# Host-side patch layout for the token embedding of a fused ViT block (tokens, attention, second attention and top-2 MoE)

A Trainium2 kernel in raw Bass, reviewed for correctness before it was run.

## The reference

~~~python
import numpy as np
import jax
import jax.numpy as jnp
def _softmax(x, axis=-1):
    return jax.nn.softmax(x, axis=axis)
def _gelu(x):
    return jax.nn.gelu(x, approximate=True)
def _silu(x):
    return jax.nn.silu(x)
def _sigmoid(x):
    return jax.nn.sigmoid(x)
def _layernorm(x, axis=-1, eps=1e-05):
    m = jnp.mean(x, axis=axis, keepdims=True)
    v = jnp.var(x, axis=axis, keepdims=True)
    return (x - m) / jnp.sqrt(v + eps)
def _scatter_add(tgt, idx, src, axis=0):
    return tgt.at[idx].add(src)
def _segment_sum(src, seg, n):
    return jax.ops.segment_sum(src, seg, n)
kernel_name = 'mk_vit_tower_d1_tok_img768_r4_faa3a1'
def setup_inputs(seed: int=0):
    np.random.seed(seed)
    _w = jnp.asarray
    def _rec_inputs():
        import jax
        import jax.numpy as jnp
        _rk = jax.random.key(seed)
        x = -1.80045e-05 + 0.999906 * jax.random.normal(jax.random.fold_in(_rk, 1), (64, 3, 96, 96), jnp.float32)
        return x
    x = _rec_inputs()
    def _L0_tok_setup():
        import jax, jax.numpy as jnp
        import numpy as np
        IMAGE_SIZE = 96
        PATCH = 16
        CHANNELS = 3
        TOKEN_DIM = 192
        NUM_PATCHES = (IMAGE_SIZE // PATCH) ** 2
        PATCH_DIM = CHANNELS * PATCH * PATCH
        N_TOKENS = NUM_PATCHES + 1
        def _fixed_pos_embedding(n_tokens, dim):
            i = np.arange(n_tokens, dtype=np.float32)[:, None]
            j = np.arange(dim, dtype=np.float32)[None, :]
            j_even = np.where(j % 2 == 0, j, j - 1)
            angle = i / np.power(10000.0, j_even / dim)
            tab = np.where(j % 2 == 0, np.sin(angle), np.cos(angle)).astype(np.float32)
            return jnp.asarray(tab)
        def _make_patches(image):
            B, C, H, Wd = image.shape
            p = PATCH
            hp, wp = (H // p, Wd // p)
            x = image.reshape(B, C, hp, p, wp, p)
            x = x.transpose(0, 1, 2, 4, 3, 5)
            return x.reshape(B, hp * wp, C * p * p)
        key = jax.random.key(seed)
        k_img, k_w, k_b, k_cls = jax.random.split(key, 4)
        image = jax.random.normal(k_img, (128, CHANNELS, IMAGE_SIZE, IMAGE_SIZE), dtype=jnp.float32)
        W = jax.random.normal(k_w, (TOKEN_DIM, PATCH_DIM), dtype=jnp.float32) / np.sqrt(PATCH_DIM)
        b = jax.random.normal(k_b, (TOKEN_DIM,), dtype=jnp.float32) * 0.01
        class_token = jax.random.normal(k_cls, (1, TOKEN_DIM), dtype=jnp.float32)
        pos_embedding = _fixed_pos_embedding(N_TOKENS, TOKEN_DIM)
        return {'image': image, 'W': W, 'b': b, 'class_token': class_token, 'pos_embedding': pos_embedding}
    _L0_tok_all = _L0_tok_setup()
    _L0_tok_in = {k: v for k, v in _L0_tok_all.items() if k in ('W', 'b', 'class_token', 'pos_embedding')}
    del _L0_tok_all
    def _L0_attn_setup():
        import jax, jax.numpy as jnp
        import numpy as np
        N_HEADS = 12
        HIDDEN = 192
        HEAD_DIM = HIDDEN // N_HEADS
        B, S = (4, 512)
        key = jax.random.key(seed)
        ks = jax.random.split(key, 7)
        bound = 1.0 / np.sqrt(HIDDEN)
        inputs = jax.random.normal(ks[0], (B, S, HIDDEN), dtype=jnp.float32)
        Wq = jax.random.uniform(ks[1], (HIDDEN, HIDDEN), jnp.float32, -bound, bound)
        bq = jax.random.uniform(ks[2], (HIDDEN,), jnp.float32, -bound, bound)
        Wk = jax.random.uniform(ks[3], (HIDDEN, HIDDEN), jnp.float32, -bound, bound)
        bk = jax.random.uniform(ks[4], (HIDDEN,), jnp.float32, -bound, bound)
        Wv = jax.random.uniform(ks[5], (HIDDEN, HIDDEN), jnp.float32, -bound, bound)
        bv = jax.random.uniform(ks[6], (HIDDEN,), jnp.float32, -bound, bound)
        return {'inputs': inputs, 'Wq': Wq, 'bq': bq, 'Wk': Wk, 'bk': bk, 'Wv': Wv, 'bv': bv}
    _L0_attn_all = _L0_attn_setup()
    _L0_attn_in = {k: v for k, v in _L0_attn_all.items() if k in ('Wq', 'bq', 'Wk', 'bk', 'Wv', 'bv')}
    del _L0_attn_all
    def _L0_ffn_setup():
        import jax, jax.numpy as jnp
        import numpy as np
        DIM = 192
        HEADS = 12
        EXPERTS = 8
        HID = 768
        TOP_K = 2
        LN_EPS = 1e-05
        def _layer_norm(x, g, b):
            mu = x.mean(-1, keepdims=True)
            var = ((x - mu) ** 2).mean(-1, keepdims=True)
            return (x - mu) * jax.lax.rsqrt(var + LN_EPS) * g + b
        def _attention(x, qkv_w, qkv_b, proj_w, proj_b):
            B, N, C = x.shape
            hd = C // HEADS
            qkv = (x @ qkv_w + qkv_b).reshape(B, N, 3, HEADS, hd).transpose(2, 0, 3, 1, 4)
            q, k, v = (qkv[0], qkv[1], qkv[2])
            attn = jax.nn.softmax(jnp.einsum('bhnd,bhmd->bhnm', q, k) * hd ** (-0.5), axis=-1)
            o = jnp.einsum('bhnm,bhmd->bhnd', attn, v).transpose(0, 2, 1, 3).reshape(B, N, C)
            return o @ proj_w + proj_b
        def _moe_mlp(xn, gate_w, w1, b1, w2, b2):
            T = xn.shape[0]
            logits = xn @ gate_w
            top_logits, top_idx = jax.lax.top_k(logits, TOP_K)
            top_gates = jax.nn.softmax(top_logits, axis=-1)
            gates = jnp.zeros((T, EXPERTS), xn.dtype).at[jnp.arange(T)[:, None], top_idx].set(top_gates)
            h = jax.nn.gelu(jnp.einsum('td,edh->teh', xn, w1) + b1, approximate=False)
            y = jnp.einsum('teh,ehd->ted', h, w2) + b2
            return jnp.einsum('ted,te->td', y, gates)
        key = jax.random.key(seed)
        ks = jax.random.split(key, 16)
        s = 0.02
        return {'x': jax.random.normal(ks[0], (8, 196, DIM), jnp.float32), 'ln1_g': jnp.ones((DIM,), jnp.float32), 'ln1_b': jnp.zeros((DIM,), jnp.float32), 'qkv_w': jax.random.normal(ks[1], (DIM, 3 * DIM), jnp.float32) * s, 'qkv_b': jnp.zeros((3 * DIM,), jnp.float32), 'proj_w': jax.random.normal(ks[2], (DIM, DIM), jnp.float32) * s, 'proj_b': jnp.zeros((DIM,), jnp.float32), 'ln2_g': jnp.ones((DIM,), jnp.float32), 'ln2_b': jnp.zeros((DIM,), jnp.float32), 'gate_w': jax.random.normal(ks[3], (DIM, EXPERTS), jnp.float32) * s, 'w1': jax.random.normal(ks[4], (EXPERTS, DIM, HID), jnp.float32) * s, 'b1': jnp.zeros((EXPERTS, HID), jnp.float32), 'w2': jax.random.normal(ks[5], (EXPERTS, HID, DIM), jnp.float32) * s, 'b2': jnp.zeros((EXPERTS, DIM), jnp.float32)}
    _L0_ffn_all = _L0_ffn_setup()
    _L0_ffn_in = {k: v for k, v in _L0_ffn_all.items() if k in ('ln1_g', 'ln1_b', 'qkv_w', 'qkv_b', 'proj_w', 'proj_b', 'ln2_g', 'ln2_b', 'gate_w', 'w1', 'b1', 'w2', 'b2')}
    del _L0_ffn_all
    return {'x': x, 'L0_tok_W': _L0_tok_in['W'], 'L0_tok_b': _L0_tok_in['b'], 'L0_tok_class_token': _L0_tok_in['class_token'], 'L0_tok_pos_embedding': _L0_tok_in['pos_embedding'], 'L0_attn_Wq': _L0_attn_in['Wq'], 'L0_attn_bq': _L0_attn_in['bq'], 'L0_attn_Wk': _L0_attn_in['Wk'], 'L0_attn_bk': _L0_attn_in['bk'], 'L0_attn_Wv': _L0_attn_in['Wv'], 'L0_attn_bv': _L0_attn_in['bv'], 'L0_ffn_ln1_g': _L0_ffn_in['ln1_g'], 'L0_ffn_ln1_b': _L0_ffn_in['ln1_b'], 'L0_ffn_qkv_w': _L0_ffn_in['qkv_w'], 'L0_ffn_qkv_b': _L0_ffn_in['qkv_b'], 'L0_ffn_proj_w': _L0_ffn_in['proj_w'], 'L0_ffn_proj_b': _L0_ffn_in['proj_b'], 'L0_ffn_ln2_g': _L0_ffn_in['ln2_g'], 'L0_ffn_ln2_b': _L0_ffn_in['ln2_b'], 'L0_ffn_gate_w': _L0_ffn_in['gate_w'], 'L0_ffn_w1': _L0_ffn_in['w1'], 'L0_ffn_b1': _L0_ffn_in['b1'], 'L0_ffn_w2': _L0_ffn_in['w2'], 'L0_ffn_b2': _L0_ffn_in['b2']}
def reference(x, L0_tok_W, L0_tok_b, L0_tok_class_token, L0_tok_pos_embedding, L0_attn_Wq, L0_attn_bq, L0_attn_Wk, L0_attn_bk, L0_attn_Wv, L0_attn_bv, L0_ffn_ln1_g, L0_ffn_ln1_b, L0_ffn_qkv_w, L0_ffn_qkv_b, L0_ffn_proj_w, L0_ffn_proj_b, L0_ffn_ln2_g, L0_ffn_ln2_b, L0_ffn_gate_w, L0_ffn_w1, L0_ffn_b1, L0_ffn_w2, L0_ffn_b2):
    import jax
    import jax.numpy as jnp
    def _L0_tok_ref(image, W, b, class_token, pos_embedding):
        import jax, jax.numpy as jnp
        import numpy as np
        IMAGE_SIZE = 96
        PATCH = 16
        CHANNELS = 3
        TOKEN_DIM = 192
        NUM_PATCHES = (IMAGE_SIZE // PATCH) ** 2
        PATCH_DIM = CHANNELS * PATCH * PATCH
        N_TOKENS = NUM_PATCHES + 1
        def _fixed_pos_embedding(n_tokens, dim):
            i = np.arange(n_tokens, dtype=np.float32)[:, None]
            j = np.arange(dim, dtype=np.float32)[None, :]
            j_even = np.where(j % 2 == 0, j, j - 1)
            angle = i / np.power(10000.0, j_even / dim)
            tab = np.where(j % 2 == 0, np.sin(angle), np.cos(angle)).astype(np.float32)
            return jnp.asarray(tab)
        def _make_patches(image):
            B, C, H, Wd = image.shape
            p = PATCH
            hp, wp = (H // p, Wd // p)
            x = image.reshape(B, C, hp, p, wp, p)
            x = x.transpose(0, 1, 2, 4, 3, 5)
            return x.reshape(B, hp * wp, C * p * p)
        patches = _make_patches(image)
        tokens = jnp.einsum('bnd,td->bnt', patches, W) + b
        B = tokens.shape[0]
        cls = jnp.broadcast_to(class_token[None, :, :], (B, 1, TOKEN_DIM))
        tokens = jnp.concatenate([cls, tokens], axis=1)
        return tokens + pos_embedding[None, :, :]
    def _L0_attn_ref(inputs, Wq, bq, Wk, bk, Wv, bv):
        import jax, jax.numpy as jnp
        import numpy as np
        N_HEADS = 12
        HIDDEN = 192
        HEAD_DIM = HIDDEN // N_HEADS
        B, S = (4, 512)
        b, s, d = inputs.shape
        h, hd = (N_HEADS, HEAD_DIM)
        def proj(W, bias):
            y = inputs @ W.T + bias
            return y.reshape(b, s, h, hd).transpose(0, 2, 1, 3)
        q = proj(Wq, bq)
        k = proj(Wk, bk)
        v = proj(Wv, bv)
        scale = 1.0 / jnp.sqrt(jnp.asarray(hd, inputs.dtype))
        scores = jnp.einsum('bhqd,bhkd->bhqk', q, k) * scale
        attn = jax.nn.softmax(scores, axis=-1)
        out = jnp.einsum('bhqk,bhkd->bhqd', attn, v)
        return out.transpose(0, 2, 1, 3).reshape(b, s, d)
    def _L0_ffn_ref(x, ln1_g, ln1_b, qkv_w, qkv_b, proj_w, proj_b, ln2_g, ln2_b, gate_w, w1, b1, w2, b2):
        import jax, jax.numpy as jnp
        import numpy as np
        DIM = 192
        HEADS = 12
        EXPERTS = 8
        HID = 768
        TOP_K = 2
        LN_EPS = 1e-05
        def _layer_norm(x, g, b):
            mu = x.mean(-1, keepdims=True)
            var = ((x - mu) ** 2).mean(-1, keepdims=True)
            return (x - mu) * jax.lax.rsqrt(var + LN_EPS) * g + b
        def _attention(x, qkv_w, qkv_b, proj_w, proj_b):
            B, N, C = x.shape
            hd = C // HEADS
            qkv = (x @ qkv_w + qkv_b).reshape(B, N, 3, HEADS, hd).transpose(2, 0, 3, 1, 4)
            q, k, v = (qkv[0], qkv[1], qkv[2])
            attn = jax.nn.softmax(jnp.einsum('bhnd,bhmd->bhnm', q, k) * hd ** (-0.5), axis=-1)
            o = jnp.einsum('bhnm,bhmd->bhnd', attn, v).transpose(0, 2, 1, 3).reshape(B, N, C)
            return o @ proj_w + proj_b
        def _moe_mlp(xn, gate_w, w1, b1, w2, b2):
            T = xn.shape[0]
            logits = xn @ gate_w
            top_logits, top_idx = jax.lax.top_k(logits, TOP_K)
            top_gates = jax.nn.softmax(top_logits, axis=-1)
            gates = jnp.zeros((T, EXPERTS), xn.dtype).at[jnp.arange(T)[:, None], top_idx].set(top_gates)
            h = jax.nn.gelu(jnp.einsum('td,edh->teh', xn, w1) + b1, approximate=False)
            y = jnp.einsum('teh,ehd->ted', h, w2) + b2
            return jnp.einsum('ted,te->td', y, gates)
        B, N, C = x.shape
        x = x + _attention(_layer_norm(x, ln1_g, ln1_b), qkv_w, qkv_b, proj_w, proj_b)
        xn = _layer_norm(x, ln2_g, ln2_b).reshape(B * N, C)
        moe_out = _moe_mlp(xn, gate_w, w1, b1, w2, b2).reshape(B, N, C)
        return x + moe_out
    h = _L0_tok_ref(x, L0_tok_W, L0_tok_b, L0_tok_class_token, L0_tok_pos_embedding)
    h = h + _L0_attn_ref(_layernorm(h, axis=-1), L0_attn_Wq, L0_attn_bq, L0_attn_Wk, L0_attn_bk, L0_attn_Wv, L0_attn_bv)
    h = h + _L0_ffn_ref(_layernorm(h, axis=-1), L0_ffn_ln1_g, L0_ffn_ln1_b, L0_ffn_qkv_w, L0_ffn_qkv_b, L0_ffn_proj_w, L0_ffn_proj_b, L0_ffn_ln2_g, L0_ffn_ln2_b, L0_ffn_gate_w, L0_ffn_w1, L0_ffn_b1, L0_ffn_w2, L0_ffn_b2)
    return h
_drawn_inputs = setup_inputs
def setup_inputs(seed=0):
    import zlib
    import numpy as np
    out = dict(_drawn_inputs(seed))
    spreads = {'L0_ffn_ln1_g': (1.0, 0.6),
     'L0_ffn_ln1_b': (0.0, 0.8),
     'L0_ffn_qkv_b': (0.0, 0.488),
     'L0_ffn_proj_b': (0.0, 0.1),
     'L0_ffn_ln2_g': (1.0, 0.6),
     'L0_ffn_ln2_b': (0.0, 0.667),
     'L0_ffn_b1': (0.0, 0.8),
     'L0_ffn_b2': (0.0, 0.1)}
    factors = {'L0_tok_b': 5.802, 'L0_attn_bq': 25.726, 'L0_attn_bk': 64.0, 'L0_ffn_qkv_w': 3.041}
    for name, (base, spread) in spreads.items():
        noise = np.random.default_rng([zlib.crc32(name.encode()), seed]).standard_normal(out[name].shape)
        drawn = base * np.exp(spread * noise) if base else spread * noise
        out[name] = jnp.asarray(drawn.astype(out[name].dtype))
    for name, factor in factors.items():
        out[name] = (out[name] * factor).astype(out[name].dtype)
    return out
~~~

## The kernel before

This version gave wrong values:

~~~text
output 0 (64, 37, 192): relative error 1.132e+00 (under 2e-2 is asked for); farthest at (16, 2, 159): -6.003011703491211 for 6.331998825073242
~~~

~~~python
import numpy as np
import concourse.bass as bass
from concourse import mybir
from contextlib import ExitStack
IMAGES, CHANNELS, SIDE, PATCH = 64, 3, 96, 16
PER_SIDE = SIDE // PATCH
PATCHES = PER_SIDE * PER_SIDE
TOK = PATCHES + 1
DIM, HEADS = 192, 12
HD = DIM // HEADS
EXPERTS, HID = 8, 768
PIX = CHANNELS * PATCH * PATCH
P = 128
TI = 3
TT = TI * TOK
NT = -(-IMAGES // TI)
TAIL = (IMAGES - (NT - 1) * TI) * TOK
GT = 2
NG = NT // GT
KC = PIX // P
D1 = DIM - P
AUG = D1 + 4
SLOT = 32
SH = P // SLOT
MT = HEADS // SH
VW = HD + 1
BIG = float(2 ** 40)
EPS = 1e-5
RSTD_OPS = 8
HC = HID // P
BT = 2
BLK = BT * TT
NB = NT // BT
def inside(t, off):
    return not isinstance(t, int) or 0 <= t + off < NT
def build(nc, x, pos, tok_b, cls, w_emb, wqk_a, wqk_b, wv_a, wv_b, ln1, ln2, proj, gate, w1, b1, w2, b2,
          ident_in, aug_in, iota_in, out):
    f32 = mybir.dt.float32
    u32 = mybir.dt.uint32
    ALU, ACT, AX = mybir.AluOpType, mybir.ActivationFunctionType, mybir.AxisListType.X
    ctx = ExitStack()
    with ctx:
        def sb(name, shape, dt=f32):
            return ctx.enter_context(nc.sbuf_tensor(name, shape, dt))
        def sem(name):
            return ctx.enter_context(nc.semaphore(name))
        ident = sb("ident", [P, P])
        posb = sb("posb", [TT, DIM])
        bias_cls = sb("bias_cls", [TT, DIM])
        wemb = sb("wemb", [P, KC, DIM])
        wqka = sb("wqka", [P, 2, 2 * MT * P])
        wqkb = sb("wqkb", [AUG, 2, 2 * MT * P])
        wva = sb("wva", [P, 2, HEADS * VW])
        wvb = sb("wvb", [AUG, 2, HEADS * VW])
        lnw = sb("lnw", [P, 2, 4])
        projw = sb("projw", [P, 2, DIM])
        gatew = sb("gatew", [P, 2, EXPERTS])
        b2s = sb("b2s", [AUG, 2, DIM])
        iota = sb("iota", [TT, NT, EXPERTS])
        patches = sb("patches", [P, 2, GT, KC, TT])
        h = sb("h", [TT, NT, DIM])
        xall = sb("xall", [TT, NT, DIM])
        oall = sb("oall", [TT, NT, DIM])
        stats = sb("stats", [TT, 4, NT, 2, 3])
        mean = sb("mean", [TT, 4, NT])
        rstd = sb("rstd", [TT, 4, NT])
        gap = sb("gap", [TT, NT])
        half = sb("half", [TT, NT])
        xn = sb("xn", [TT, 2, DIM])
        xt_a = sb("xt_a", [P, 2, TT])
        xt_b = sb("xt_b", [AUG, 2, TT])
        qx = sb("qx", [P, 2, MT, SH, TT])
        kt = sb("kt", [P, 2, MT, TT])
        vt = sb("vt", [TT, 2, HEADS, VW])
        mx = sb("mx", [TT, MT, P])
        pt = sb("pt", [TT, HEADS, TT])
        rs = sb("rs", [TT, HEADS])
        onorm = sb("onorm", [TT, DIM])
        xnt_a = sb("xnt_a", [P, NT * TT])
        xnt_b = sb("xnt_b", [AUG, NT * TT])
        logits = sb("logits", [TT, NT, EXPERTS])
        first = sb("first", [TT, NT, EXPERTS])
        second = sb("second", [TT, NT, EXPERTS])
        gm = sb("gm", [TT, 4, NT])
        gates = sb("gates", [TT, NT, EXPERTS])
        w1s = sb("w1s", [P, 2, 2, HID])
        w2s = sb("w2s", [P, 2, HC, DIM])
        ht = sb("ht", [P, 1, HC, BLK])
        res = h
        bank = [ctx.enter_context(nc.psum_tensor(f"bank{i}", [P, 512], f32)) for i in range(5)]
        s_ps = ctx.enter_context(nc.psum_tensor("s_ps", [P, 3, 512], f32))
        allbanks = [b[:, :] for b in bank] + [s_ps[:, i, :] for i in range(3)]
        v_ps, q_ps, k_ps, o_ps, m_ps = bank
        consts = sem("consts")
        wemb_in, wqkv_in, late_in = sem("wemb_in"), sem("wqkv_in"), sem("late_in")
        x_in = [sem("x_in0"), sem("x_in1")]
        zeroed, posb_a, posb_ready = sem("zeroed"), sem("posb_a"), sem("posb_ready")
        half_set = sem("half_set")
        em_done, ea_done = sem("em_done"), sem("ea_done")
        block = ctx.enter_context(nc.Block())
        L = [dict((n, sem(f"{n}_{l}")) for n in (
            "stat", "rstd", "xn", "t_done", "xt", "q_done", "k_done", "v_done", "q_ready", "k_ready",
            "v_ready", "s_done", "max", "mt_done", "m_ready", "st_done", "exp", "av", "rec", "nrm", "norm"))
            for l in range(2)]
        x0, xstat, xrstd = sem("x0"), sem("xstat"), sem("xrstd")
        ot_done, ot_ready, pj_done, x2, x2stat, x2rstd, resd = (
            sem(n) for n in ("ot_done", "ot_ready", "pj_done", "x2", "x2stat", "x2rstd", "resd"))
        nn, nt_done, nt_ready, g_done, logits_in, gchain, gdiff, gexp = (
            sem(n) for n in ("nn", "nt_done", "nt_ready", "g_done", "logits_in", "gchain", "gdiff", "gexp"))
        w_in = [sem("w_in0"), sem("w_in1")]
        h_done, gelu, y_done, y_added, stored = (sem(n) for n in ("h_done", "gelu", "y_done", "y_added", "stored"))
        CONSTS = 16 * (1 + 2 * TI + 4)
        @block.sync
        def _(sp):
            def load_group(g, p):
                sp.dma_start(patches[:, p].rearrange("p g c t -> p (g c t)"),
                             x[bass.ds(g, 1), :, :].rearrange("a p n -> (a p) n")).then_inc(x_in[p], 16)
            load_group(0, 0)
            sp.dma_start(ident[:, :], ident_in).then_inc(consts, 16)
            sp.dma_start(wemb[:, :, :], w_emb.rearrange("(c p) d -> p c d", p=P)).then_inc(wemb_in, 16)
            load_group(1, 1)
            for i in range(TI):
                sp.dma_start(posb[i * TOK:(i + 1) * TOK, :], pos).then_inc(consts, 16)
            sp.dma_start(bias_cls[:, :], tok_b).then_inc(posb_a, 16)
            sp.wait_ge(posb_a, 16)
            for i in range(TI):
                sp.dma_start(bias_cls[i * TOK:i * TOK + 1, :], cls).then_inc(consts, 16)
            for i in range(2):
                sp.dma_start(xt_b[D1:AUG, i, :], aug_in[:, 0:TT]).then_inc(consts, 16)
            sp.dma_start(xnt_b[D1:AUG, :], aug_in).then_inc(consts, 16)
            sp.dma_start(iota[:, :, :], iota_in).then_inc(consts, 16)
            sp.dma_start(wqka[:, :, :], wqk_a.rearrange("l p n -> p l n")).then_inc(wqkv_in, 16)
            sp.dma_start(wqkb[:, :, :], wqk_b.rearrange("l p n -> p l n")).then_inc(wqkv_in, 16)
            sp.dma_start(wva[:, :, :], wv_a.rearrange("l p n -> p l n")).then_inc(wqkv_in, 16)
            sp.dma_start(wvb[:, :, :], wv_b.rearrange("l p n -> p l n")).then_inc(wqkv_in, 16)
            sp.dma_start(lnw[:, 0, :], ln1).then_inc(late_in, 16)
            sp.dma_start(lnw[:, 1, :], ln2).then_inc(late_in, 16)
            sp.dma_start(projw[:, 0, :], proj[0:P, :]).then_inc(late_in, 16)
            sp.dma_start(projw[0:D1 + 1, 1, :], proj[P:, :]).then_inc(late_in, 16)
            sp.dma_start(gatew[:, 0, :], gate[0:P, :]).then_inc(late_in, 16)
            sp.dma_start(gatew[0:D1, 1, :], gate[P:, :]).then_inc(late_in, 16)
            with sp.Fori(2, NG - 1, 2) as g:
                for p in range(2):
                    sp.wait_ge(em_done, (g + p - 1) * GT)
                    load_group(g + p, p)
            sp.wait_ge(em_done, (NG - 2) * GT)
            load_group(NG - 1, 0)
            def load_expert(e, p):
                sp.dma_start(w1s[:, p, 0, :], w1[e, 0:P, :]).then_inc(w_in[p], 16)
                sp.dma_start(w1s[0:D1, p, 1, :], w1[e, P:, :]).then_inc(w_in[p], 16)
                sp.dma_start(w1s[D1:D1 + 1, p, 1, :], b1[bass.ds(e, 1), :]).then_inc(w_in[p], 16)
                sp.dma_start(b2s[D1:D1 + 1, p, :], b2[bass.ds(e, 1), :]).then_inc(w_in[p], 16)
                sp.dma_start(w2s[:, p, :, :], w2[e].rearrange("(c p) d -> p c d", p=P)).then_inc(w_in[p], 16)
            for e in range(2):
                load_expert(e, e)
            with sp.Fori(2, EXPERTS - 1, 2) as e:
                for p in range(2):
                    sp.wait_ge(y_done, (e + (p - 1)) * NB)
                    load_expert(e + p, p)
            with sp.Fori(0, NT - 1) as t:
                sp.wait_ge(y_added, (EXPERTS - 1) * NT + t + 1)
                sp.dma_start(out[bass.ds(t, 1), :, :].rearrange("a t d -> (a t) d"),
                             res[:, bass.ds(t, 1), :].rearrange("p a d -> p (a d)")).then_inc(stored, 16)
            sp.wait_ge(y_added, EXPERTS * NT)
            sp.dma_start(out[NT - 1, 0:TAIL, :], res[0:TAIL, NT - 1, :]).then_inc(stored, 16)
            sp.wait_ge(stored, 16 * NT)
        @block.tensor
        def _(pe):
            def embed(g, p):
                pe.wait_ge(x_in[p], 8 * (g - p) + 16)
                for j in range(GT):
                    if not isinstance(g, int) or g >= 1:
                        pe.wait_ge(ea_done, g * GT + j - 1)
                    for c in range(KC):
                        last = nc.tensor.matmul(allbanks[6 + j % 2][0:TT, 0:DIM],
                                                patches[:, p, j, c, :], wemb[:, c, :],
                                                start=(c == 0), stop=(c == KC - 1))
                    last.then_inc(em_done, 1)
            pe.wait_ge(consts, CONSTS)
            pe.wait_ge(wemb_in, 16)
            embed(0, 0)
            with pe.Fori(1, NG - 1, 2) as g:
                embed(g, 1)
                embed(g + 1, 0)
            pe.wait_ge(wqkv_in, 64)
            for l in range(2):
                s = L[l]
                def tr(t, p):
                    pe.wait_ge(s["xn"], t + 1)
                    if not isinstance(t, int) or t >= 1:
                        pe.wait_ge(s["xt"], t)
                    nc.tensor.transpose(o_ps[:, 256:256 + TT], xn[:, p, 0:P], ident[0:TT, 0:TT])
                    nc.tensor.transpose(o_ps[0:D1, 384:384 + TT], xn[:, p, P:DIM],
                                        ident[0:TT, 0:TT]).then_inc(s["t_done"], 1)
                def qkv(t, p):
                    pe.wait_ge(s["xt"], t + 1)
                    for o, ps, name in ((0, q_ps, "q_done"), (MT, k_ps, "k_done")):
                        for m in range(MT):
                            c0 = (o + m) * P
                            nc.tensor.matmul(ps[:, m * TT:(m + 1) * TT], wqka[:, l, c0:c0 + P], xt_a[:, p, :],
                                             start=True, stop=False)
                            last = nc.tensor.matmul(ps[:, m * TT:(m + 1) * TT], wqkb[:, l, c0:c0 + P],
                                                    xt_b[:, p, :], start=False, stop=True)
                        last.then_inc(s[name], 1)
                    if not isinstance(t, int) or t >= 1:
                        pe.wait_ge(s["v_ready"], t)
                    nc.tensor.matmul(v_ps[0:TT, 0:HEADS * VW], xt_a[:, p, :], wva[:, l, :], start=True, stop=False)
                    nc.tensor.matmul(v_ps[0:TT, 0:HEADS * VW], xt_b[:, p, :], wvb[:, l, :], start=False,
                                     stop=True).then_inc(s["v_done"], 1)
                def scores(t, p):
                    pe.wait_ge(s["q_ready"], t + 1)
                    pe.wait_ge(s["k_ready"], t + 1)
                    for m in range(MT):
                        if not isinstance(t, int) or t >= 1:
                            pe.wait_ge(s["exp"], 3 * t - 2 + m)
                        for i in range(SH):
                            last = nc.tensor.matmul(s_ps[0:TT, m, i * TT:(i + 1) * TT], qx[:, p, m, i, :],
                                                    kt[:, p, m, :], start=True, stop=True)
                        last.then_inc(s["s_done"], 1)
                def max_t(t):
                    pe.wait_ge(s["max"], t + 1)
                    for m in range(MT):
                        last = nc.tensor.transpose(m_ps[:, m * TT:(m + 1) * TT], mx[:, m, :], ident[0:TT, 0:TT])
                    last.then_inc(s["mt_done"], 1)
                def scores_t(t, p):
                    pe.wait_ge(s["m_ready"], t + 1)
                    for m in range(MT):
                        nc.tensor.matmul(s_ps[0:TT, m, 0:SH * TT], kt[:, p, m, :],
                                         qx[:, p, m, :, :].rearrange("p i t -> p (i t)"),
                                         start=True, stop=True).then_inc(s["st_done"], 1)
                def attend(t, p):
                    pe.wait_ge(s["exp"], 3 * t + 3)
                    pe.wait_ge(s["v_ready"], t + 1)
                    if not isinstance(t, int) or t >= 1:
                        pe.wait_ge(s["norm"], t)
                    for hd in range(HEADS):
                        last = nc.tensor.matmul(o_ps[0:TT, hd * VW:(hd + 1) * VW], pt[:, hd, :], vt[:, p, hd, :],
                                                start=True, stop=True)
                    last.then_inc(s["av"], 1)
                def step(t, p):
                    scores(t, p)
                    if inside(t, 1):
                        qkv(t + 1, 1 - p)
                    max_t(t)
                    if inside(t, -1):
                        attend(t - 1, 1 - p)
                    if inside(t, 2):
                        tr(t + 2, p)
                    scores_t(t, p)
                tr(0, 0)
                tr(1, 1)
                qkv(0, 0)
                step(0, 0)
                with pe.Fori(1, NT - 4, 2) as t:
                    step(t, 1)
                    step(t + 1, 0)
                for t in range(NT - 3, NT):
                    step(t, t % 2)
                attend(NT - 1, 1)
            pe.wait_ge(late_in, 16 * 6)
            def oproj(t, p):
                pe.wait_ge(ot_ready, t + 1)
                if not isinstance(t, int) or t >= 2:
                    pe.wait_ge(x2, t - 1)
                nc.tensor.matmul(bank[2 + p][0:TT, 0:DIM], xt_a[:, p, :], projw[:, 0, :], start=True, stop=False)
                nc.tensor.matmul(bank[2 + p][0:TT, 0:DIM], xt_b[0:D1 + 1, p, :], projw[0:D1 + 1, 1, :],
                                 start=False, stop=True).then_inc(pj_done, 1)
            def pair(first, second):
                def two(t):
                    first(t + 1, 1)
                    second(t, 0)
                    first(t + 2, 0)
                    second(t + 1, 1)
                first(0, 0)
                two(0)
                with pe.Fori(2, NT - 3, 2) as t:
                    two(t)
                first(NT - 1, 1)
                second(NT - 2, 0)
                second(NT - 1, 1)
            def oproj_t(t, p):
                pe.wait_ge(nn, t + 1)
                if not isinstance(t, int) or t >= 2:
                    pe.wait_ge(ot_ready, t - 1)
                nc.tensor.transpose(bank[p][:, 0:TT], xn[:, p, 0:P], ident[0:TT, 0:TT])
                nc.tensor.transpose(bank[p][0:D1, P:P + TT], xn[:, p, P:DIM], ident[0:TT, 0:TT]).then_inc(ot_done, 1)
            pair(oproj_t, oproj)
            def n_t(t, p):
                pe.wait_ge(nn, NT + t + 1)
                if not isinstance(t, int) or t >= 2:
                    pe.wait_ge(nt_ready, t - 1)
                nc.tensor.transpose(bank[p][:, 0:TT], xn[:, p, 0:P], ident[0:TT, 0:TT])
                nc.tensor.transpose(bank[p][0:D1, P:P + TT], xn[:, p, P:DIM], ident[0:TT, 0:TT]).then_inc(nt_done, 1)
            def n_g(t, p):
                pe.wait_ge(nt_ready, t + 1)
                if not isinstance(t, int) or t >= 2:
                    pe.wait_ge(logits_in, t - 1)
                nc.tensor.matmul(bank[2 + p][0:TT, 0:EXPERTS], xt_a[:, p, :], gatew[:, 0, :], start=True, stop=False)
                nc.tensor.matmul(bank[2 + p][0:TT, 0:EXPERTS], xt_b[0:D1, p, :], gatew[0:D1, 1, :],
                                 start=False, stop=True).then_inc(g_done, 1)
            pair(n_t, n_g)
            def ex_h(col, p, n):
                if not isinstance(n, int) or n >= 1:
                    pe.wait_ge(gelu, n)
                for c in range(HC):
                    o = s_ps[:, c // 2, (c % 2) * BLK:(c % 2 + 1) * BLK]
                    nc.tensor.matmul(o, w1s[:, p, 0, c * P:(c + 1) * P], xnt_a[:, bass.ds(col, BLK)],
                                     start=True, stop=False)
                    last = nc.tensor.matmul(o, w1s[0:D1 + 1, p, 1, c * P:(c + 1) * P],
                                            xnt_b[0:D1 + 1, bass.ds(col, BLK)], start=False, stop=True)
                last.then_inc(h_done, 1)
            def ex_y(p, n):
                pe.wait_ge(gelu, n + 1)
                if not isinstance(n, int) or n >= 1:
                    pe.wait_ge(y_added, BT * n)
                for j in range(BT):
                    for c in range(HC):
                        nc.tensor.matmul(bank[j][0:TT, 0:DIM], ht[:, 0, c, j * TT:(j + 1) * TT],
                                         w2s[:, p, c, :], start=(c == 0), stop=False)
                    last = nc.tensor.matmul(bank[j][0:TT, 0:DIM], xt_b[D1:D1 + 1, 0, :], b2s[D1:D1 + 1, p, :],
                                            start=False, stop=True)
                last.then_inc(y_done, 1)
            with pe.Fori(0, EXPERTS - 1, 2) as e:
                for p in range(2):
                    with pe.Fori(0, NB) as b:
                        n = pe.snap((e + p) * NB + b)
                        col = pe.snap(b * BLK)
                        pe.wait_ge(w_in[p], 40 * e + 80)
                        ex_h(col, p, n)
                        ex_y(p, n)
        @block.vector
        def _(dve):
            V = nc.vector
            def emb_add(t, j):
                dve.wait_ge(em_done, t + 1)
                V.tensor_tensor(h[:, bass.ds(t, 1), :].rearrange("p a d -> p (a d)"),
                                allbanks[6 + j][0:TT, 0:DIM], posb[:, :], ALU.add).then_inc(ea_done, 1)
                tile_stats(h, t, 0, ea_done, L[0]["stat"])
            def tile_stats(src, t, which, written, stat_s):
                dve.wait_ge(written, t + 1)
                dve.wait_ge(zeroed, 2)
                V.bn_stats(stats[:, which, bass.ds(t, 1)].rearrange("p a h c -> p (a h c)"),
                           src[:, bass.ds(t, 1), :].rearrange("p a d -> p (a d)")).then_inc(stat_s, 1)
            def normalise(src, t, p, which, done):
                V.tensor_scalar(xn[:, p, :], src[:, bass.ds(t, 1), :].rearrange("p a d -> p (a d)"),
                                mean[:, which, bass.ds(t, 1)],
                                rstd[:, which, bass.ds(t, 1)], ALU.subtract, ALU.mult).then_inc(done, 1)
            V.memset(qx[:, :, :, :, :], 0.0).then_inc(zeroed, 1)
            V.memset(mx[:, :, :], 0.0).then_inc(zeroed, 1)
            dve.wait_ge(zeroed, 2)
            dve.wait_ge(consts, CONSTS)
            V.tensor_tensor(posb[:, :], posb[:, :], bias_cls[:, :], ALU.add).then_inc(posb_ready, 1)
            dve.wait_ge(posb_ready, 1)
            with dve.Fori(0, NT - 1, 2) as t:
                emb_add(t, 0)
                emb_add(t + 1, 1)
            dve.wait_ge(late_in, 16 * 6)
            for l in range(2):
                s = L[l]
                src, which = (h, 0) if l == 0 else (xall, 2)
                if l == 1:
                    dve.wait_ge(xrstd, RSTD_OPS)
                    with dve.Fori(0, NT) as t:
                        V.tensor_scalar(xall[:, bass.ds(t, 1), :].rearrange("p a d -> p (a d)"),
                                        h[:, bass.ds(t, 1), :].rearrange("p a d -> p (a d)"),
                                        mean[:, 1, bass.ds(t, 1)],
                                        rstd[:, 1, bass.ds(t, 1)], ALU.subtract, ALU.mult).then_inc(x0, 1)
                        tile_stats(xall, t, 2, x0, s["stat"])
                def ln(t, p):
                    normalise(src, t, p, which, s["xn"])
                def xt_ev(t, p):
                    dve.wait_ge(s["t_done"], t + 1)
                    if l == 0:
                        V.tensor_copy(xt_a[:, p, :], o_ps[:, 256:256 + TT])
                        V.tensor_copy(xt_b[0:D1, p, :], o_ps[0:D1, 384:384 + TT]).then_inc(s["xt"], 1)
                    else:
                        V.tensor_scalar(xt_a[:, p, :], o_ps[:, 256:256 + TT], lnw[:, 0, 0:1], lnw[:, 0, 1:2],
                                        ALU.mult, ALU.add)
                        V.tensor_scalar(xt_b[0:D1, p, :], o_ps[0:D1, 384:384 + TT], lnw[0:D1, 0, 2:3],
                                        lnw[0:D1, 0, 3:4], ALU.mult, ALU.add).then_inc(s["xt"], 1)
                def k_ev(t, p):
                    dve.wait_ge(s["k_done"], t + 1)
                    V.tensor_copy(kt[:, p, :, :].rearrange("p m t -> p (m t)"),
                                  k_ps[:, 0:MT * TT]).then_inc(s["k_ready"], 1)
                def v_ev(t, p):
                    dve.wait_ge(s["v_done"], t + 1)
                    if not isinstance(t, int) or t >= 2:
                        dve.wait_ge(s["av"], t - 1)
                    V.tensor_copy(vt[:, p, :, :].rearrange("p h d -> p (h d)"),
                                  v_ps[0:TT, 0:HEADS * VW]).then_inc(s["v_ready"], 1)
                def maxes(t):
                    for m in range(MT):
                        dve.wait_ge(s["s_done"], 3 * t + m + 1)
                        last = V.tensor_reduce(
                            mx[:, m, :].rearrange("p (i c) -> p i c", c=SLOT)[:, :, 0:1],
                            s_ps[0:TT, m, 0:SH * TT].rearrange("p (i t) -> p i t", t=TT), AX, ALU.max, negate=True)
                    last.then_inc(s["max"], 1)
                def take(t):
                    dve.wait_ge(s["av"], t + 1)
                    o = o_ps[0:TT, 0:HEADS * VW].rearrange("p (h d) -> p h d", d=VW)
                    V.reciprocal(rs[:, :], o[:, :, HD:VW].rearrange("p h a -> p (h a)")).then_inc(s["rec"], 1)
                    dve.wait_ge(s["rec"], t + 1)
                    tile = (onorm[:, :] if l == 0 else
                            oall[:, bass.ds(t, 1), :].rearrange("p a d -> p (a d)"))
                    V.tensor_tensor(tile.rearrange("p (h d) -> p h d", d=HD), o[:, :, 0:HD],
                                    rs[:, :].rearrange("p (h a) -> p h a", a=1).to_broadcast([TT, HEADS, HD]),
                                    ALU.mult).then_inc(s["norm"], 1)
                    if l == 0:
                        dve.wait_ge(s["norm"], t + 1)
                        ht_ = h[:, bass.ds(t, 1), :].rearrange("p a d -> p (a d)")
                        V.tensor_tensor(ht_, ht_, onorm[:, :], ALU.add).then_inc(s["nrm"], 1)
                        tile_stats(h, t, 1, s["nrm"], xstat)
                def step(t, p):
                    maxes(t)
                    if inside(t, 1):
                        k_ev(t + 1, 1 - p)
                        v_ev(t + 1, 1 - p)
                    if inside(t, 2):
                        xt_ev(t + 2, p)
                    if inside(t, -1):
                        take(t - 1)
                    if inside(t, 3):
                        ln(t + 3, 1 - p)
                dve.wait_ge(s["rstd"], RSTD_OPS)
                ln(0, 0)
                ln(1, 1)
                xt_ev(0, 0)
                ln(2, 0)
                xt_ev(1, 1)
                k_ev(0, 0)
                v_ev(0, 0)
                step(0, 0)
                with dve.Fori(1, NT - 4, 2) as t:
                    step(t, 1)
                    step(t + 1, 0)
                for t in range(NT - 3, NT):
                    step(t, t % 2)
                take(NT - 1)
            def pair(zero, first, second):
                def two(t):
                    first(t + 1, 1)
                    zero(t + 2, 0)
                    second(t, 0)
                    first(t + 2, 0)
                    zero(t + 3, 1)
                    second(t + 1, 1)
                zero(0, 0)
                zero(1, 1)
                first(0, 0)
                two(0)
                with dve.Fori(2, NT - 3, 2) as t:
                    two(t)
                first(NT - 1, 1)
                second(NT - 2, 0)
                second(NT - 1, 1)
            dve.wait_ge(L[1]["norm"], NT)
            def o_cp(t, p):
                V.tensor_copy(xn[:, p, :], oall[:, bass.ds(t, 1), :].rearrange("p a d -> p (a d)")).then_inc(nn, 1)
            def o_ev(t, p):
                dve.wait_ge(ot_done, t + 1)
                if not isinstance(t, int) or t >= 2:
                    dve.wait_ge(pj_done, t - 1)
                V.tensor_copy(xt_a[:, p, :], bank[p][:, 0:TT])
                V.tensor_copy(xt_b[0:D1, p, :], bank[p][0:D1, P:P + TT]).then_inc(ot_ready, 1)
            def o_add(t, p):
                dve.wait_ge(pj_done, t + 1)
                xs = xall[:, bass.ds(t, 1), :].rearrange("p a d -> p (a d)")
                V.tensor_tensor(xs, bank[2 + p][0:TT, 0:DIM], xs, ALU.add).then_inc(x2, 1)
                tile_stats(xall, t, 3, x2, x2stat)
                hs = h[:, bass.ds(t, 1), :].rearrange("p a d -> p (a d)")
                V.tensor_tensor(hs, hs, xs, ALU.add).then_inc(resd, 1)
            pair(o_cp, o_ev, o_add)
            dve.wait_ge(x2rstd, RSTD_OPS)
            def n_ln(t, p):
                normalise(xall, t, p, 3, nn)
            def n_ev(t, p):
                dve.wait_ge(nt_done, t + 1)
                if not isinstance(t, int) or t >= 2:
                    dve.wait_ge(g_done, t - 1)
                V.tensor_scalar(xt_a[:, p, :], bank[p][:, 0:TT], lnw[:, 1, 0:1], lnw[:, 1, 1:2], ALU.mult, ALU.add)
                V.tensor_scalar(xt_b[0:D1, p, :], bank[p][0:D1, P:P + TT], lnw[0:D1, 1, 2:3], lnw[0:D1, 1, 3:4],
                                ALU.mult, ALU.add)
                V.tensor_scalar(xnt_a[:, bass.ds(t * TT, TT)], bank[p][:, 0:TT], lnw[:, 1, 0:1], lnw[:, 1, 1:2],
                                ALU.mult, ALU.add)
                V.tensor_scalar(xnt_b[0:D1, bass.ds(t * TT, TT)], bank[p][0:D1, P:P + TT], lnw[0:D1, 1, 2:3],
                                lnw[0:D1, 1, 3:4], ALU.mult, ALU.add).then_inc(nt_ready, 1)
            def n_gate(t, p):
                dve.wait_ge(g_done, t + 1)
                V.tensor_copy(logits[:, bass.ds(t, 1), :].rearrange("p a e -> p (a e)"),
                              bank[2 + p][0:TT, 0:EXPERTS]).then_inc(logits_in, 1)
            dve.wait_ge(resd, NT)
            pair(n_ln, n_ev, n_gate)
            chained = [0]
            def link(ins):
                ins.then_inc(gchain, 1)
                chained[0] += 1
                dve.wait_ge(gchain, chained[0])
            def wide(a):
                return a.rearrange("p (t a) -> p t a", a=1).to_broadcast([TT, NT, EXPERTS])
            def find(onehot, top_):
                link(V.tensor_reduce(top_, logits[:, :, :], AX, ALU.max))
                link(V.tensor_tensor(onehot, logits[:, :, :], wide(top_), ALU.is_equal))
                link(V.tensor_scalar(onehot, onehot, -float(EXPERTS), float(EXPERTS), ALU.mult, ALU.add))
                link(V.tensor_tensor(onehot, onehot, iota[:, :, :], ALU.add))
                link(V.tensor_reduce(gm[:, 3, :], onehot, AX, ALU.min))
                link(V.tensor_tensor(onehot, iota[:, :, :], wide(gm[:, 3, :]), ALU.is_equal))
            dve.wait_ge(logits_in, NT)
            find(first[:, :, :], gm[:, 0, :])
            link(V.tensor_scalar(second[:, :, :], first[:, :, :], -1.0, 1.0, ALU.mult, ALU.add))
            link(V.tensor_tensor(logits[:, :, :], logits[:, :, :], second[:, :, :], ALU.mult))
            link(V.tensor_scalar(second[:, :, :], first[:, :, :], -3.0e38, None, ALU.mult))
            link(V.tensor_tensor(logits[:, :, :], logits[:, :, :], second[:, :, :], ALU.add))
            find(second[:, :, :], gm[:, 1, :])
            V.tensor_tensor(gm[:, 1, :], gm[:, 1, :], gm[:, 0, :], ALU.subtract).then_inc(gdiff, 1)
            dve.wait_ge(gexp, 1)
            link(V.tensor_scalar(gm[:, 0, :], gm[:, 1, :], 1.0, None, ALU.add))
            link(V.reciprocal(gm[:, 0, :], gm[:, 0, :]))
            link(V.tensor_tensor(gm[:, 1, :], gm[:, 1, :], gm[:, 0, :], ALU.mult))
            link(V.tensor_tensor(first[:, :, :], first[:, :, :], wide(gm[:, 0, :]), ALU.mult))
            link(V.tensor_tensor(second[:, :, :], second[:, :, :], wide(gm[:, 1, :]), ALU.mult))
            link(V.tensor_tensor(gates[:, :, :], first[:, :, :], second[:, :, :], ALU.add))
            with dve.Fori(0, EXPERTS) as e:
                with dve.Fori(0, NB) as b:
                    dve.wait_ge(y_done, e * NB + b + 1)
                    for j in range(BT):
                        hs = h[:, bass.ds(b * BT + j, 1), :].rearrange("p a d -> p (a d)")
                        g1 = gates[:, bass.ds(b * BT + j, 1), bass.ds(e, 1)].rearrange("p a e -> p (a e)")
                        V.scalar_tensor_tensor(out=hs, in0=bank[j][0:TT, 0:DIM], scalar=g1, in1=hs,
                                               op0=ALU.mult, op1=ALU.add).then_inc(y_added, 1)
        @block.scalar
        def _(act):
            A = nc.scalar
            act.wait_ge(zeroed, 2)
            for l in range(2):
                s = L[l]
                def q_ev(t, p):
                    act.wait_ge(s["q_done"], t + 1)
                    for i in range(SH):
                        last = A.copy(qx[i * SLOT:(i + 1) * SLOT, p, :, i, :],
                                      q_ps[i * SLOT:(i + 1) * SLOT, 0:MT * TT].rearrange("p (m t) -> p m t", t=TT))
                    last.then_inc(s["q_ready"], 1)
                def m_ev(t, p):
                    act.wait_ge(s["mt_done"], t + 1)
                    for i in range(SH):
                        last = A.copy(qx[i * SLOT:i * SLOT + 1, p, :, i, :],
                                      m_ps[i * SLOT:i * SLOT + 1, 0:MT * TT].rearrange("p (m t) -> p m t", t=TT))
                    last.then_inc(s["m_ready"], 1)
                def exps(t):
                    for m in range(MT):
                        act.wait_ge(s["st_done"], 3 * t + m + 1)
                        A.activation(pt[:, m * SH:(m + 1) * SH, :].rearrange("p h t -> p (h t)"),
                                     s_ps[0:TT, m, 0:SH * TT], ACT.Exp, scale=HD ** -0.5).then_inc(s["exp"], 1)
                def step(t, p):
                    if inside(t, 1):
                        q_ev(t + 1, 1 - p)
                    m_ev(t, p)
                    exps(t)
                q_ev(0, 0)
                step(0, 0)
                with act.Fori(1, NT - 4, 2) as t:
                    step(t, 1)
                    step(t + 1, 0)
                for t in range(NT - 3, NT):
                    step(t, t % 2)
            act.wait_ge(gdiff, 1)
            A.activation(gm[:, 1, :], gm[:, 1, :], ACT.Exp).then_inc(gexp, 1)
            with act.Fori(0, EXPERTS * NB) as n:
                act.wait_ge(h_done, n + 1)
                if True:
                    act.wait_ge(y_done, n)
                A.activation(ht[:, 0, :, :].rearrange("p (a c) t -> p a c t", c=2),
                             s_ps[:, :, 0:2 * BLK].rearrange("p a (c t) -> p a c t", c=2),
                             ACT.Gelu).then_inc(gelu, 1)
        @block.gpsimd
        def _(pool):
            pool.memset(half[:, :], -0.5).then_inc(half_set, 1)
            pool.wait_ge(half_set, 1)
            for which, stat_s, done in ((0, L[0]["stat"], L[0]["rstd"]), (1, xstat, xrstd),
                                        (2, L[1]["stat"], L[1]["rstd"]), (3, x2stat, x2rstd)):
                pool.wait_ge(stat_s, NT)
                def col(h_, c):
                    return stats[:, which, :, h_, c:c + 1].rearrange("p t a -> p (t a)")
                var = rstd[:, which, :]
                steps = (
                    lambda: pool.tensor_tensor(mean[:, which, :], col(0, 1), col(1, 1), ALU.add),
                    lambda: pool.tensor_scalar(mean[:, which, :], mean[:, which, :], 0.5, None, ALU.mult),
                    lambda: pool.tensor_tensor(gap[:, :], col(0, 1), mean[:, which, :], ALU.subtract),
                    lambda: pool.tensor_tensor(gap[:, :], gap[:, :], gap[:, :], ALU.mult),
                    lambda: pool.tensor_tensor(var, col(0, 2), col(1, 2), ALU.add),
                    lambda: pool.tensor_scalar(var, var, 1.0 / DIM, EPS, ALU.mult, ALU.add),
                    lambda: pool.tensor_tensor(var, var, gap[:, :], ALU.add),
                    lambda: pool.tensor_tensor(var, var, half[:, :], ALU.pow),
                )
                for n, op in enumerate(steps):
                    op().then_inc(done, 1)
                    if n + 1 < len(steps):
                        pool.wait_ge(done, n + 1)
def _slots(wa, ba, wb, bb):
    w = np.zeros((DIM + 4, 2, MT, SH, SLOT), np.float32)
    for n, (wm, bm) in enumerate(((wa, ba), (wb, bb))):
        w[:DIM, n, :, :, 4:4 + HD] = wm.reshape(DIM, MT, SH, HD)
        w[DIM, n, :, :, 4:4 + HD] = bm.reshape(MT, SH, HD)
    w[DIM, 1, :, :, 0] = 1.0
    for i in range(TI):
        w[DIM + 1 + i, 0, :, :, 1 + i] = 1.0
        w[DIM, 1, :, :, 1 + i] = -BIG
        w[DIM + 1 + i, 1, :, :, 1 + i] = BIG
    return w.reshape(DIM + 4, 2 * MT * P)
def _values(wm, bm):
    w = np.zeros((DIM + 4, HEADS, VW), np.float32)
    w[:DIM, :, :HD] = wm.reshape(DIM, HEADS, HD)
    w[DIM, :, :HD] = bm.reshape(HEADS, HD)
    w[DIM, :, HD] = 1.0
    return w.reshape(DIM + 4, HEADS * VW)
def kernel(**inputs):
    import concourse.bacc as bacc
    from concourse.bass_utils import run_bass_kernel_spmd
    a = {k: np.asarray(v) for k, v in inputs.items()}
    qkv_w = a["L0_ffn_qkv_w"].reshape(DIM, 3, DIM)
    qkv_b = a["L0_ffn_qkv_b"].reshape(3, DIM)
    qk = np.stack([_slots(a["L0_attn_Wq"].T, a["L0_attn_bq"], a["L0_attn_Wk"].T, a["L0_attn_bk"]),
                   _slots(qkv_w[:, 0], qkv_b[0], qkv_w[:, 1], qkv_b[1])])
    vv = np.stack([_values(a["L0_attn_Wv"].T, a["L0_attn_bv"]), _values(qkv_w[:, 2], qkv_b[2])])
    def ln(g, b):
        w = np.zeros((P, 4), np.float32)
        w[:, 0], w[:, 1] = g[:P], b[:P]
        w[:D1, 2], w[:D1, 3] = g[P:], b[P:]
        return w
    aug = np.zeros((4, NT * TT), np.float32)
    aug[0] = 1.0
    for i in range(TI):
        aug[1 + i] = np.tile(np.repeat(np.arange(TI) == i, TOK), NT)
    pt = a["x"].reshape(IMAGES, CHANNELS, PER_SIDE, PATCH, PER_SIDE, PATCH).transpose(0, 2, 4, 1, 3, 5)
    px = np.zeros((NT * TI, TOK, PIX), np.float32)
    px[:IMAGES, 1:] = pt.reshape(IMAGES, PATCHES, PIX)
    px = px.reshape(NG, GT, TT, KC, P).transpose(0, 4, 1, 3, 2).reshape(NG, P, GT * KC * TT)
    arrays = {
        "x": px, "pos": a["L0_tok_pos_embedding"],
        "tok_b": np.repeat(a["L0_tok_b"].reshape(1, DIM), TT, 0), "cls": a["L0_tok_class_token"],
        "w_emb": a["L0_tok_W"].T,
        "wqk_a": qk[:, :P], "wqk_b": qk[:, P:], "wv_a": vv[:, :P], "wv_b": vv[:, P:],
        "ln1": ln(a["L0_ffn_ln1_g"], a["L0_ffn_ln1_b"]), "ln2": ln(a["L0_ffn_ln2_g"], a["L0_ffn_ln2_b"]),
        "proj": np.concatenate([a["L0_ffn_proj_w"], a["L0_ffn_proj_b"].reshape(1, DIM)]),
        "gate": a["L0_ffn_gate_w"], "w1": a["L0_ffn_w1"], "b1": a["L0_ffn_b1"],
        "w2": a["L0_ffn_w2"], "b2": a["L0_ffn_b2"],
        "ident": np.eye(P, dtype=np.float32), "aug": aug,
        "iota": np.tile(np.arange(EXPERTS, dtype=np.float32), (TT, NT, 1)),
    }
    arrays = {k: np.ascontiguousarray(v) for k, v in arrays.items()}
    nc = bacc.Bacc("TRN2", target_bir_lowering=False, num_devices=1)
    args = [nc.dram_tensor(f"in_{k}", v.shape, mybir.dt.from_np(v.dtype), kind="ExternalInput").ap()
            for k, v in arrays.items()]
    out = nc.dram_tensor("out", (NT, TT, DIM), mybir.dt.float32, kind="ExternalOutput").ap()
    build(nc, *args, out)
    r = run_bass_kernel_spmd(nc, [{f"in_{k}": v for k, v in arrays.items()}], core_ids=[0])
    return r.results[0]["out"].reshape(NT * TT, DIM)[:IMAGES * TOK].reshape(IMAGES, TOK, DIM)
~~~

## The change

The kernel runs a whole ViT layer on one core: patch embedding with class token and position table, a first attention, then a block with its own attention and a top-2 mixture of experts. Three images of 37 tokens share one 111-row tile, and extra query/key slots mask attention across images. The change rearranges the image on the host so that the 36 rows of 768 pixels are formed in the axis order that the reference's `_make_patches` uses. The device program is unchanged.

~~~diff
--- before.py
+++ after.py
@@ -629,9 +629,9 @@
     aug = np.zeros((4, NT * TT), np.float32)
     aug[0] = 1.0
     for i in range(TI):
         aug[1 + i] = np.tile(np.repeat(np.arange(TI) == i, TOK), NT)
-    pt = a["x"].reshape(IMAGES, CHANNELS, PER_SIDE, PATCH, PER_SIDE, PATCH).transpose(0, 2, 4, 1, 3, 5)
+    pt = a["x"].reshape(IMAGES, CHANNELS, PER_SIDE, PATCH, PER_SIDE, PATCH).transpose(0, 1, 2, 4, 3, 5)
     px = np.zeros((NT * TI, TOK, PIX), np.float32)
     px[:IMAGES, 1:] = pt.reshape(IMAGES, PATCHES, PIX)
     px = px.reshape(NG, GT, TT, KC, P).transpose(0, 4, 1, 3, 2).reshape(NG, P, GT * KC * TT)
     arrays = {
~~~

## The check

The check is the build for the chip, then a run in the instruction-level simulator with its race detector on. The run must end, and the outputs must be finite and agree with the reference within bounds. The ways it can end:

A. it passes
B. a data race: two accesses to the same memory (SBUF, PSUM or DRAM) that nothing orders, a PSUM bank conflict among them
C. a semaphore race: a wait that different increments can meet, or an increment or clear that is not ordered with a wait and can change what the wait sees
D. deadlock or hang: instructions wait on each other for ever, whether the build finds the cycle, the simulator stops, or the run times out
E. NaN or inf turns up in an output or on the way
F. wrong values: finite, but they differ from the reference by more than the check allows
G. a read of memory that was never written or still holds another tile's data, or an access out of bounds
H. the build refuses the kernel: no space, an operand or instruction that the hardware rules do not allow, or a check of the builder such as low-precision accumulation
I. the chip stops the program with an error

## The review, before the run

**What changed.** Only the host transpose that feeds `px` differs, now `.transpose(0, 1, 2, 4, 3, 5)`. Shapes, instruction streams, semaphores and addresses are the same as in the version that ran to its end with finite values. Races, deadlock, build refusal and unwritten reads do not depend on pixel values, so the live questions are values and NaN.

**The patch layout.** The reference reshapes to (B, C, hp, p, wp, p), transposes by (0, 1, 2, 4, 3, 5), and reshapes straight to (B, 36, 768). Channels therefore stay outermost, and each row holds three 16x16 blocks of one channel. The old order (0, 2, 4, 1, 3, 5) gave conventional patches, which are different rows. The new array is (64, 3, 6, 6, 16, 16) and `pt.reshape(IMAGES, PATCHES, PIX)` flattens it exactly as the reference does.

The old error fits this one cause. Wrong patch rows share only the position and bias part with the right ones. With patch variance near 1 and position variance near 0.5, the expected relative error is about sqrt(2 · 1/1.5) = 1.15, against the reported 1.132.

**Embedding.** `px` becomes (NG, P, GT·KC·TT) with pixel = c·128 + p, matching `w_emb.rearrange("(c p) d -> p c d", p=P)`. Row 0 of each image is zero, so the class row gets `cls + pos[0]`. Group loads: `8 * (g - p) + 16` gives 16 at g=1 and 32 at g=2. Safe.

**LayerNorm.** Two 96-element halves are combined as (M2a + M2b)/192 + eps + gap², then raised to -0.5. This is the biased variance, provided the third `bn_stats` column is count times variance. Eight increments meet `RSTD_OPS = 8`.

**Attention.** Head = 4m + i in `_slots`, `pt` and `vt` alike. Key mask slots are -2^40 + 2^40 = 0 exactly within an image and -2^40 across images. The negated row maximum goes into query slot 0 against key slot 0 = 1, before the 0.25 scale inside the exponential. `q_ev` rewrites slot 0 to zero for each tile, so the first score pass is clean. The ones column of `vt` gives the denominator. Padding images hold ordinary finite rows, so no sum is zero.

**Second block.** `xall` is the normalised h; ln1 gain and bias are applied after the transpose. `qkv_w.reshape(DIM, 3, DIM)` matches the reference's q, k, v split. The projection bias rides on the ones row. `hs + xs` accumulates h plus x after attention, and the MoE adds onto that, which matches both residuals.

**Gating.** `find` picks the lowest index among ties. The second pass masks the first choice with -3e38. The gates are 1/(1+e) and e/(1+e) with e = exp(l2 − l1), a two-way softmax. A near-tie flipped by rounding would alter a token or so out of 2368 by a fraction of the MoE term, far under 2e-2.

**Experts.** b1 and b2 come in through ones rows at partition 64. Five loads give 80 per expert, so `40 * e + 80` is right for e = 0, 2, 4, 6. Reloads wait for `(e + (p - 1)) * NB`, the end of expert e+p−2. `ht` chunk order a·2 + c matches the `w2s` chunks. `y_added` reaches EXPERTS·NT = 176.

**PSUM accumulation.** Several groups share a bank, but each runs from start to stop before the next starts there. The Trainium skill's PSUM page says a starting matmul clears status bits and leaves data, so finished columns survive.

**Output.** 21·111 + 37 = 2368 rows, which is the host slice.

**Least trust.** The previous 1.13 error could hide a smaller fault later in the chain. The likeliest carriers are the `bn_stats` column meaning and the Gelu variant, since the reference wants the erf form. Each stage was traced against the reference and none disagrees.

Chances: A 93%, B 1%, C 0.5%, D 0.5%, E 0.5%, F 4%, G 0.2%, H 0.2%, I 0.1%.

Forecast: A

## The result

The version passed the check.

## Why

The deciding evidence is the pair of runs. The earlier version finished with finite values and a relative error of 1.132e+00. One host line changed, and the new version passed.

**Layout.** The reference transposes (B, C, hp, p, wp, p) by (0, 1, 2, 4, 3, 5) and flattens to 36 rows of 768, with channels still outermost. The new `.transpose(0, 1, 2, 4, 3, 5)` followed by `pt.reshape(IMAGES, PATCHES, PIX)` does the same. Each row is three consecutive 16x16 blocks of one channel, 12 rows per channel. The old (0, 2, 4, 1, 3, 5) built one three-channel patch per row. Both orders flatten to the same shape, so no check of the flattened shape could separate them. Row pixel c·128 + p meets its weight through `w_emb.rearrange("(c p) d -> p c d", p=P)`. A different split there would scramble the dot product with no error.

**Embedding buffers.** A slot is reloaded after `sp.wait_ge(em_done, (g + p - 1) * GT)`, which is the end of group g+p−2. The last wait in slot 0 is `8 * (g - p) + 16` = 96 at g = 10, matching six loads of 16 each.

**Shared bank `o_ps`.** It holds attention outputs in columns 0 to 203 and transposes from 256. Vector runs `xt_ev(t + 2, p)` before `take(t - 1)`, so the tile's transposes are complete before `take` reads the bank. `attend` waits with `pe.wait_ge(s["norm"], t)` before writing again. For `attend(0)` that wait is for 0, so `attend(0)` gets no order from it. It follows `max_t(1)` in code order, whose `max` count comes from `maxes(1)`, and that comes after `xt_ev(2, 0)` on Vector. Swapping `xt_ev` and `take` would let Tensor write the bank while Vector reads it.

**Query slots.** `q_ev(t + 1, 1 - p)` overwrites the slot last read by `scores_t(t - 1)`. Scalar has already run `exps(t - 1)`, which waited for all three `st_done` counts of that tile. The same copy resets slot 0 to zero for the next maximum pass.

**Masking.** `_slots` gives a key −BIG plus BIG, exactly zero, in its own image's slot and −2^40 in the others. Both terms come from the same stored constant with opposite signs, and the other terms of that slot are zero, so they cancel.

**PSUM groups.** `qkv` and `ex_h` place several accumulations in one bank, each run from start to stop before the next begins. The Trainium skill's PSUM page says a starting matmul clears status bits over the bank but not data, so finished columns survive. Interleaving the groups would lose partial sums.

**Experts.** Slot p receives five loads of 16 per expert, and `40 * e + 80` gives 80, 160, 240 and 320. `ht` is rewritten after `act.wait_ge(y_done, n)`, and the output banks after `pe.wait_ge(y_added, BT * n)`. Eight experts over 22 tiles give 176 `y_added` increments, the final count that `sync` waits for.

**Not settled.** The pass does not give the error margin. No run with other input seeds, or with a stage left out, is shown. Individual intermediates such as the statistics columns are confirmed only through the final output.

## On a chip

The Trainium skill's ScalarE page gives table fits error budgets, and an error in the attentions' Exp, which comes before the gating, could turn a near-tied top-2 choice the other way. Pairs such as the two `xt_a`/`xt_b` copies signal only on the second; the Trainium skill's VectorE page says the drain between Vector instructions is not a data-visibility fence, and nothing shown tests this pair on a chip.

## The review in hindsight

The forecast was right. The step that decided it was following the axes: the review compared the reference's transpose and flatten with the host's, and saw that the old order made "different rows" of the same shape. It also used the unchanged device program to carry over the earlier run's freedom from races, deadlock, build refusal and unwritten reads, which is sound because the diff touches no instruction and no address or wait depends on pixel values. It rightly left values and NaN as the live questions.

One real flaw is the match it drew between "sqrt(2 · 1/1.5) = 1.15" and the reported 1.132. That estimate is for the embedding rows, while the reported figure is for the final output, after two attentions, an added normalised copy of h and the expert sum. The closeness is suggestive only. The axis argument carried the forecast without it.

The review also gave the attention pipeline's orderings almost no lines. It leaned on the earlier run for `o_ps`, `qx` and `s_ps`, though the code orders each of them by waits that could have been quoted. The `bn_stats` columns and the Gelu form were fairly named as open, and the pass is consistent with both being as the reference needs.

## What to carry to other kernels

When a kernel's inputs are rearranged on the host, compare the reference's reshape and transpose axis by axis, including which axis is outermost at the final flatten. Two orders can give the same shape and different rows, and a large finite error can be the only symptom. When a fix touches host data alone, check that shapes are unchanged and that no address, loop count or wait depends on the data. If so, what the earlier run showed about synchronisation still applies, and review effort belongs first on the numerics that the old error may have hidden.
